# A change to a kernel

A Trainium2 kernel in Tile. Each change is traced through the code before it is run; then its result is given, and at the end why.

## The inputs

From the reference program:

~~~python
kernel_name = 'mk_adj_seq_d2_adj_512_3ed22e'
def setup_inputs(seed: int = 0):
    np.random.seed(seed)
    _w = jnp.asarray
    def _rec_inputs():
        import jax
        import jax.numpy as jnp
        _gk = jax.random.key(seed)
        x = 7.22e-05 + 1 * jax.random.normal(jax.random.fold_in(_gk, 1), (64, 256, 512), jnp.float32)
        _a = jax.random.bernoulli(jax.random.fold_in(_gk, 2), 0.03125, (64, 256, 256))
        _a = jnp.logical_or(_a, jnp.swapaxes(_a, -1, -2))
        _a = jnp.logical_or(_a, jnp.eye(256, dtype=bool))
        _af = _a.astype(jnp.float32)
        adj = _af
        return x, adj
    x, adj = _rec_inputs()
    def _L0_gnn_setup():
        import jax, jax.numpy as jnp
        import numpy as np
        BS, N, H = (8, 2048, 512)
        NEG_INF = -1000000000.0
        LEAKY_SLOPE = 0.01
        key = jax.random.key(seed)
        ks = jax.random.split(key, 8)
        feats = jax.random.normal(ks[0], (BS, N, H), dtype=jnp.float32)
        adj = jax.random.randint(ks[1], (BS, N, N), 0, 2).astype(jnp.float32)
        adj = jnp.maximum(adj, jnp.eye(N, dtype=jnp.float32)[None])
        s = 1.0 / np.sqrt(H)
        return {'feats': feats, 'adj_mat': adj, 'fc_w': jax.random.normal(ks[2], (H, H), dtype=jnp.float32) * s, 'fc_b': jax.random.normal(ks[3], (H,), dtype=jnp.float32) * s, 'q_w': jax.random.normal(ks[4], (1, H), dtype=jnp.float32) * s, 'q_b': jax.random.normal(ks[5], (1,), dtype=jnp.float32) * s, 'k_w': jax.random.normal(ks[6], (1, H), dtype=jnp.float32) * s, 'k_b': jax.random.normal(ks[7], (1,), dtype=jnp.float32) * s}
    _L0_gnn_all = _L0_gnn_setup()
    _L0_gnn_in = {k: v for k, v in _L0_gnn_all.items() if k in ('fc_w', 'fc_b', 'q_w', 'q_b', 'k_w', 'k_b', )}
    del _L0_gnn_all
    def _L1_gnn_setup():
        import jax, jax.numpy as jnp
        import numpy as np
        NUM_HEADS = 8
        EPS = 1e-09
        key = jax.random.key(seed)
        ks = jax.random.split(key, 8)
        B, N, D = (2, 2048, 512)
        s = 1.0 / np.sqrt(D)
        x = jax.random.normal(ks[0], (B, N, D), dtype=jnp.float32)
        adjacency = jax.random.uniform(ks[1], (B, N, N), dtype=jnp.float32)
        W_q = jax.random.normal(ks[2], (D, D), dtype=jnp.float32) * s
        W_k = jax.random.normal(ks[3], (D, D), dtype=jnp.float32) * s
        W_v = jax.random.normal(ks[4], (D, D), dtype=jnp.float32) * s
        b_q = jnp.zeros((D,), jnp.float32)
        b_k = jnp.zeros((D,), jnp.float32)
        b_v = jnp.zeros((D,), jnp.float32)
        w_g = jax.random.normal(ks[5], (2 * D,), dtype=jnp.float32) * (1.0 / np.sqrt(2 * D))
        b_g = jnp.zeros((), jnp.float32)
        return {'x': x, 'adjacency': adjacency, 'W_q': W_q, 'b_q': b_q, 'W_k': W_k, 'b_k': b_k, 'W_v': W_v, 'b_v': b_v, 'w_g': w_g, 'b_g': b_g}
    _L1_gnn_all = _L1_gnn_setup()
    _L1_gnn_in = {k: v for k, v in _L1_gnn_all.items() if k in ('W_q', 'b_q', 'W_k', 'b_k', 'W_v', 'b_v', 'w_g', 'b_g', )}
    del _L1_gnn_all
    return {
        "x": x,
        "adj": adj,
        "L0_gnn_fc_w": _L0_gnn_in["fc_w"],
        "L0_gnn_fc_b": _L0_gnn_in["fc_b"],
        "L0_gnn_q_w": _L0_gnn_in["q_w"],
        "L0_gnn_q_b": _L0_gnn_in["q_b"],
        "L0_gnn_k_w": _L0_gnn_in["k_w"],
        "L0_gnn_k_b": _L0_gnn_in["k_b"],
        "L1_gnn_W_q": _L1_gnn_in["W_q"],
        "L1_gnn_b_q": _L1_gnn_in["b_q"],
        "L1_gnn_W_k": _L1_gnn_in["W_k"],
        "L1_gnn_b_k": _L1_gnn_in["b_k"],
        "L1_gnn_W_v": _L1_gnn_in["W_v"],
        "L1_gnn_b_v": _L1_gnn_in["b_v"],
        "L1_gnn_w_g": _L1_gnn_in["w_g"],
        "L1_gnn_b_g": _L1_gnn_in["b_g"],
    }
~~~

## The kernel

This version passes the check below. Parts that the changes do not touch are left out, as marked.

~~~python
from contextlib import ExitStack
import concourse.bass as bass
import concourse.tile as tile
from concourse import act_sets
from concourse import mybir
from concourse.bass import ts
from concourse.masks import make_identity
from concourse._compat import with_exitstack
F32 = mybir.dt.float32
I32 = mybir.dt.int32
AF = mybir.ActivationFunctionType
ALU = mybir.AluOpType
AX = mybir.AxisListType
ENGINES = {getattr(mybir.EngineType, e) for e in ("PE", "DVE", "Activation", "Pool", "SP")}
P = 128
# ... lines 16 to 38 left out
):
    nc = tc.nc
    NB, N, D = x.shape
    NH = 8
    HD = D // NH
    B = 32
    RS = P // 4
    NC = D // P
    TPG = N // P
    GP = 2
    T = GP * TPG
    TOK = GP * N
    NG = NB // GP
    SCALE = 1.0 / HD**0.5
    HALF = D // 2
# ... lines 54 to 57 left out
    both = [i for i, a in enumerate(act_sets.SETS) if a.name == "natural_log_exp_and_others"]
# ... lines 59 to 69 left out
    def column(src, tag, pool=const, q=nc.sync):
        t = pool.tile([P, NC], F32, tag=tag, name=tag)
        q.dma_start(t, src.rearrange("(c p) -> p c", p=P))
        return t
    def row(src, tag, pool=const):
        n = src.shape[0]
        t = pool.tile([P, n], F32, tag=tag, name=tag)
        nc.sync.dma_start(t, src.unsqueeze(0).to_broadcast([P, n]))
        return t
    def weights(src, tag, pool):
        t = pool.tile([P, NC, D], F32, tag=tag, name=tag)
        nc.sync.dma_start(t, src.rearrange("(c p) d -> p c d", p=P))
        return t
    def transposed_weights(w, pool, take, copy):
        t = pool.tile([P, NC, D], F32, tag="fcT", name="fcT")
        for hc in range(NC):
# ... lines 86 to 88 left out
            copy(t[:, hc, :], pt)
        return t
    wk_row = const.tile([P, D], F32, tag="wk_row", name="wk_row")
    wq_row = const.tile([P, D], F32, tag="wq_row", name="wq_row")
    kqc = const.tile([P, 1], F32, tag="kqc", name="kqc")
    NR, NCHECK = 6, 3
    recip0 = const.tile([P, NG, T], F32, tag="recip0", name="recip0")
    recip1 = const.tile([P, NR, GP, NC, N // B], F32, tag="recip1", name="recip1")
    def fast():
        main = ExitStack()
        with main:
            one = main.enter_context(tc.tile_pool(name="one", bufs=1))
            wts = main.enter_context(tc.tile_pool(name="wts", bufs=1))
            two = main.enter_context(tc.tile_pool(name="two", bufs=2))
# ... lines 103 to 120 left out
            def load_adj(g):
                a_sb = one.tile([P, TPG, GP * N // B, B], F32, tag="adj", name=f"adj_{g}")
                src = af[ts(g, TOK), :].rearrange(
                    "(b r) (j q c) -> q r j b c", r=B, q=P // B, c=B
                )
                for q in range(P // B):
                    nc.sync.dma_start(a_sb[q * B : (q + 1) * B], src[q])
                return a_sb
            def load_x(g):
                x_sb = one.tile([P, T, D], F32, tag="x", name=f"x_{g}")
# ... lines 131 to 141 left out
            fc_nat = one.tile([P, T, D], F32, tag="xT", name="fc_nat")
# ... lines 143 to 149 left out
            rows_0 = rows_of_chunks([q_w[0], k_w[0], fc_b], "rows_0", "oTs")
            x_0 = load_x(0)
# ... lines 152 to 154 left out
            adj_0 = load_adj(0)
# ... lines 156 to 159 left out
            def columns(rows, cols, name):
                n = rows.shape[0]
# ... lines 162 to 167 left out
            wgc_row = row(w_g[D : 2 * D], "wgc_row")
            def rows_of_x():
# ... lines 170 to 175 left out
                rows = one.tile([2, D], F32, tag="junk", name="rows_qk_sb")
                nc.scalar.copy(rows, pr)
                return rows
            def spread_rows(rows):
                for n, dst in enumerate((wq_row, wk_row)):
# ... lines 181 to 185 left out
                    nc.scalar.copy(dst, pt)
            def constant():
                both = two.tile([P, NC], F32, tag="c", name="qk_col")
                part = two.tile([P, 2, T], F32, tag="part", name="qk_fcb")
                nc.vector.tensor_tensor(both, qw_col, kw_col, ALU.add)
                nc.vector.tensor_tensor(both, both, fcb_col, ALU.mult)
                nc.vector.tensor_reduce(part[:, 0, 0:1], both, AX.X, ALU.add)
                pk = bank("pk", False)
                nc.tensor.matmul(
                    pk[:, 0:1], lhsT=part[:, 0, 0:1].to_broadcast([P, P]), rhs=ones[:, 0, 0:1],
                    start=True, stop=True,
                )
                return lambda: nc.vector.scalar_tensor_tensor(
                    kqc, pk[:, 0:1], qb, kb, ALU.add, ALU.add
                )
            def constants_of_projections():
                pc = bank("pc", False)[:, 0:HALF]
                for c in range(NC):
                    for n, (w, o) in enumerate(((wq_sb, 0), (wq_sb, 1), (wv_sb, 0), (wv_sb, 1))):
                        nc.tensor.matmul(
                            pc[ts(n, RS), :], lhsT=fcb_col[:, c : c + 1].to_broadcast([P, RS]),
                            rhs=w[:, c, o * HALF : (o + 1) * HALF],
# ... lines 208 to 210 left out
                rows = two.tile([P, HALF], F32, tag="xt", name="pc_rows")
                nc.scalar.copy(rows, pc)
# ... lines 213 to 222 left out
            def block(w, r, c):
                return w[:, 2 * r : 2 * r + 2, c * HALF : (c + 1) * HALF]
            def blocks_of_weights(w, name):
                a11, a12, a21, a22 = (block(w, f, o) for o, f in ((0, 0), (0, 1), (1, 0), (1, 1)))
                s = wts.tile([P, 3, 2, HALF], F32, tag=f"{name}_s", name=f"{name}_s")
                a_w[name] = {1: a11, 2: a12, 3: s[:, 2], 4: a22, 5: a21, 6: s[:, 0], 7: s[:, 1]}
                return [
                    lambda: nc.vector.tensor_tensor(s[:, 1], a11, a21, ALU.subtract),
                    lambda: nc.vector.tensor_tensor(a21, a21, a22, ALU.add),
# ... lines 232 to 243 stand in the diff
                    return b.rearrange("p (a n m) -> p a n m", a=P // B, m=B)
                def by_chunks(b):
                    return b.rearrange("p (t c n) -> p c t n", t=TPG, c=2)
                def place(b):
                    return b.rearrange("p (n a m) -> p a n m", a=P // B, m=B)
                b11, b12, b21, b22 = (xp[:, f, k] for f, k in ((0, 0), (0, 1), (1, 0), (1, 1)))
                s = one.tile([P, 4, TPG * HALF], F32, tag="tb", name=name)
                given = [by_pieces(b) for b in (b11, b12, b21, b22)]
                t = [place(s[:, n]) for n in range(4)]
                sums = ((given[1], given[0]), (given[3], t[0]), (given[3], given[1]), (given[2], t[1]))
                xc = one.tile([P, 3, TPG * HALF], F32, tag="xT", name=f"{name}_c")
                def issue(n):
                    nc.vector.tensor_tensor(t[n], *sums[n], ALU.subtract)
                def copy(n):
                    nc.scalar.copy(place(xc[:, n]), (given[0], given[2], given[3])[n])
# ... lines 259 to 261 left out
                for n, b in ((1, b11), (2, b21), (3, b22)):
                    blocks[n] = moving(b)
                copies = blocks | {n + 1: by_chunks(xc[:, n]) for n in range(3)}
                return blocks, copies, issue, copy
            class Product:
# ... lines 267 to 269 left out
                def add(self, n, dst, start):
                    a, b = a_w[self.a][n], self.b[n]
                    l, r = (b, a) if self.rows else (a, b)
                    for m in range(2):
                        for k in range(2):
                            o, lk, rk = dst[:, m], l[:, k], r[:, k]
                            if len(rk.shape) == 3:
                                o = o.rearrange("p (t n) -> p t n", t=TPG)
                            elif len(rk.shape) == 4:
                                o = o.rearrange("p (t a m) -> p t a m", t=TPG, m=B)
                            nc.tensor.matmul(
                                o, lhsT=lk[:, ts(m, P)] if len(lk.shape) == 2 else lk[:, m], rhs=rk,
                                start=(start and m == 0 and k == 0), stop=(m == 1 and k == 1),
                                skip_group_check=True,
                            )
                def fresh(self, n):
# ... lines 286 to 292 stand in the diff
                    for m in range(2):
                        nc.scalar.activation(
                            dst[:, m], src[:, m], AF.Identity,
                            bias=self.bias[:, 2 * o + m : 2 * o + m + 1],
                        )
                def keep(self, src, o, n):
                    s = four.tile([P, 2, HALF], F32, tag="s", name=f"{self.name}_s{n}")
# ... lines 300 to 306 stand in the diff
                    if not self.onto:
                        self.s1 = self.keep(self.r, 0, 1)
                        return
                    self.r1 = whole_bank(f"{self.name}_2").rearrange("p (m k) -> p m k", m=2)
                    nc.scalar.copy(self.r1, self.r)
                def p2(self):
# ... lines 313 to 316 left out
                def sum_00(self):
# ... lines 318 to 321 left out
                def p6(self):
                    self.add(6, self.r, False)
                    self.s2 = self.keep(self.r, 1, 2)
                def p7(self):
                    self.r2 = self.fresh(7)
                def p5(self):
                    self.add(5, self.r, False)
                    self.s4 = self.keep(self.r, 1, 4)
                def sum_11(self):
                    self.sum(1, 1, self.r2, self.s4)
                def p3(self):
                    self.add(3, self.r, False)
                    self.read(self.out(0, 1), self.r, 0)
                def p4(self):
                    self.add(4, self.r2, False)
                def sum_10(self):
                    self.sum(1, 0, self.r2, self.s2)
            class Mixed(Product):
                def __init__(self, name, a, b, out, r):
                    super().__init__(name, a, b, out, True)
                    self.recip = r
                def keep(self, src, o, n):
# ... lines 344 to 350 stand in the diff
                    return s
                def sum(self, o, k, src, s):
# ... lines 353 to 359 stand in the diff
                    self.r1 = whole_bank(f"{self.name}_2").rearrange("p (m k) -> p m k", m=2)
                    nc.scalar.copy(self.r1, self.r)
                def p2(self):
                    self.add(2, self.r1, False)
                def sum_00(self):
                    self.sum(0, 0, self.r1, self.out(0, 0))
                def p3(self):
                    self.r3 = self.fresh(3)
                def sum_01(self):
                    self.sum(0, 1, self.r3, self.out(0, 1))
            class Mix:
                def __init__(self, name, a, b, out):
                    self.name, self.a, self.b, self.out = name, a, b, out
                def add(self, n, dst, start):
                    for g in range(GP):
                        for m in range(2):
                            nc.tensor.matmul(
                                dst[:, g, m], lhsT=self.a[n][:, g, ts(m, P)], rhs=self.b[n][:, g],
                                start=(start and g == 0 and m == 0), stop=(g == GP - 1 and m == 1),
                                skip_group_check=True,
                            )
                def fresh(self, n):
                    dst = bank(f"{self.name}_{n}").rearrange("p (g m k) -> p g m k", g=GP, m=2)
                    self.add(n, dst, True)
                    return dst
                def keep(self, src, n):
                    s = four.tile([P, GP, 2, N // 2], F32, tag="s", name=f"{self.name}_s{n}")
                    nc.scalar.copy(s, src)
                    return s
                def sum(self, o, k, src, s):
                    nc.vector.tensor_tensor(self.out(o, k), src, s, ALU.add)
                def p1(self):
                    self.r = self.fresh(1)
                def keep_1(self):
                    self.s1 = self.keep(self.r, 1)
                def p7(self):
                    self.r2 = self.fresh(7)
                def keep_7(self):
                    self.s7 = self.keep(self.r2, 7)
                def p6(self):
                    self.add(6, self.r, False)
                def keep_2(self):
                    self.s2 = self.keep(self.r, 2)
                def p2(self):
                    self.r1 = self.fresh(2)
                def sum_00(self):
                    self.sum(0, 0, self.r1, self.s1)
                def p5(self):
                    self.add(5, self.r, False)
                def sum_11(self):
                    self.sum(1, 1, self.r, self.s7)
                def p4(self):
                    self.add(4, self.r2, False)
                def sum_10(self):
                    self.sum(1, 0, self.r2, self.s2)
                def p3(self):
                    self.add(3, self.r, False)
                def read_3(self):
                    nc.scalar.copy(self.out(0, 1), self.r)
            def dot_rows(src, w_row, init, dst, name):
                junk = one.tile([P, D], F32, tag="junk", name=name)
                nc.vector.tensor_tensor_reduce(
                    out=junk, in0=src, in1=w_row, scale=1.0, scalar=init,
                    op0=ALU.mult, op1=ALU.add, accum_out=dst,
                )
            v_all = one.tile([P, T, D], F32, tag="v", name="v")
# ... lines 426 to 428 left out
            class Group:
# ... lines 430 to 434 left out
                def load_adj(self):
                    self.a = load_adj(self.g)
                def load_x(self):
                    self.x = load_x(self.g)
                def dot_k(self, t):
# ... lines 440 to 443 left out
                def dot_q(self, t):
# ... lines 445 to 447 left out
                def adjt(self, mask=False):
                    g = self.g
                    self.am = two.tile([P, TPG, GP, N], F32, tag="am", name=f"am_{g}")
                    self.e0 = one.tile([P, TPG, GP, N], F32, tag="e0", name=f"e0_{g}")
# ... lines 452 to 454 left out
                    if mask:
                        nc.vector.tensor_scalar(e0, am, 1.0, 1e9, ALU.subtract, ALU.mult)
                def mask(self):
# ... lines 458 to 461 left out
                def add_eps(self):
                    am = self.am.rearrange("p j g i -> p (j g i)")
                    nc.scalar.activation(am, am, AF.Identity, bias=eps)
                def queries(self):
# ... lines 466 to 472 left out
                    nc.scalar.copy(self.qrow, pt)
                def turn_q(self):
                    self.qt = two.tile([P, B], F32, tag="qt", name=f"qt_{self.g}")
                    nc.vector.transpose(self.qt, self.q)
                def spread(self):
# ... lines 478 to 484 left out
                def weights(self, jc):
                    for gr in range(GP):
                        self.logits(jc, gr)
                    self.leaky(jc)
                def logits(self, jc, gr):
# ... lines 490 to 494 left out
                def leaky(self, jc):
# ... lines 496 to 498 left out
                def turn_0(self):
# ... lines 500 to 507 left out
                def part_0(self):
                    nc.vector.tensor_reduce(
                        self.parts_all[:, ALL - TOK // B : ALL],
                        self.es0t.rearrange("p (m c) -> p m c", c=B), AX.X, ALU.add,
                    )
                def recip(self):
# ... lines 514 to 524 left out
                    for q in range(P // B):
                        rows = slice(q * B, (q + 1) * B)
                        nc.scalar.copy(
# ... lines 528 to 530 left out
                def sums(self):
# ... lines 532 to 539 left out
                    self.sms = one.tile([P, P], F32, tag="oTs", name=f"sms_{self.g}")
                    nc.scalar.copy(self.sms, sm)
# ... lines 542 to 547 left out
                def begin_mix(self):
                    g, half = self.g, N // 2
                    self.yT = one.tile([P, NC, TOK], F32, tag="xT", name=f"yT_{g}")
                    self.xs = one.tile([P, 4, GP, HALF], F32, tag="tb", name=f"xs_{g}")
                    self.et = one.tile([P, 3, GP, half], F32, tag="oTs", name=f"et_{g}")
# ... lines 553 to 560 left out
                    es0 = self.es0.rearrange("p (g i n) -> p i g n", g=GP, n=half)
                    xs, et = self.xs, self.et
                    self.sums_x = (
                        (xs[:, 0], self.xb21, self.xb22, ALU.subtract),
                        (xs[:, 1], self.xb11, xs[:, 0], ALU.subtract),
                        (xs[:, 2], self.xb21, self.xb11, ALU.subtract),
                        (xs[:, 3], self.xb12, xs[:, 1], ALU.subtract),
                    )
                    self.sums_e = (
                        (et[:, 0], self.eb12, self.eb11, ALU.subtract),
                        (et[:, 1], self.eb22, et[:, 0], ALU.add),
                        (et[:, 2], self.eb21, et[:, 1], ALU.subtract),
# ... lines 573 to 579 left out
                    yT = self.yT.rearrange("p (f m) (g k n) -> p f k g m n", f=2, g=GP, n=half)
                    self.y = Mix(f"y_{g}", a, b, lambda o, k: yT[:, o, k])
                def sum_x(self, n):
                    dst, l, r, op = self.sums_x[n]
                    nc.gpsimd.tensor_tensor(dst, l, r, op)
                def sum_e(self, n):
                    dst, l, r, op = self.sums_e[n]
                    nc.vector.tensor_tensor(dst, l, r, op)
# ... lines 588 to 598 stand in the diff
                    fp = v_all
                    for t in range(T):
                        pt = bank(f"xTp_{g}_{t}", False)
                        for c in range(NC):
                            nc.tensor.transpose(pt[:, ts(c, P)], self.x[:, t, ts(c, P)], ident)
                        nc.vector.tensor_copy(
                            xT[:, :, ts(t, P)], pt.rearrange("p (c n) -> p c n", c=NC)
# ... lines 606 to 608 left out
                    fcT = transposed_weights(fc_nat, wts, lambda name: bank(name, False), nc.scalar.copy)
                    for t in range(T):
                        self.dot_q(t)
                    def product(t):
                        pp = bank(f"fp_{g}_{t}")
                        for c in range(NC):
                            nc.tensor.matmul(
                                pp, lhsT=xT[:, c, ts(t, P)], rhs=fcT[:, c, :],
                                start=(c == 0), stop=(c == NC - 1),
                            )
                        nc.scalar.copy(fp[:, t, :], pp)
# ... lines 620 to 622 left out
                    for t in range(T):
                        self.dot_k(t)
                    self.adjt(True)
# ... lines 626 to 628 left out
                    self.add_eps()
# ... lines 630 to 634 left out
                    self.sums()
# ... lines 636 to 639 left out
                    self.begin()
                    sums = blocks_of_weights(wv_sb, "v") + blocks_of_weights(fcT, "fc")
                    for t in range(T):
# ... lines 643 to 649 left out
                        for issue in sums[2 * t : 2 * t + 2]:
# ... lines 651 to 655 left out
                        if t > 0:
                            self.x1t(t - 1)
                    self.x1t(T - 1)
# ... lines 659 to 667 stand in the diff
                    self.c = two.tile([P, T], F32, tag="c", name=f"c_{g}")
                    self.qT = one.tile([P, NC, TOK], F32, tag="qT", name=f"qT_{g}")
                    self.kT = one.tile([P, NC, TOK], F32, tag="kT", name=f"kT_{g}")
                    self.v = v_all
                    b, c, self.xsum, self.copy = blocks_of_x1(self.x1T, f"t1b_{g}")
                    self.pv = Product(f"pv_{g}", "v", c, to_v, True, onto=g > 0)
# ... lines 674 to 680 stand in the diff
                    )
                    self.xt = xt
                def put(self, o, k):
                    d = drams.tile([P, TPG * HALF], F32, tag="x1", name=f"xd_{self.g}_{o}{k}")
                    nc.sync.dma_start(d, self.xt)
                    self.d[o, k] = d
                def fetch(self, o, k):
                    src = self.d[o, k].rearrange("(a r) (q n) -> q r a n", r=B, q=P // B)
                    dst = self.x1T[:, o, k].rearrange("(q r) (a n) -> q r a n", r=B, a=P // B)
                    for q in range(P // B):
                        nc.sync.dma_start(dst[q], src[q])
                def x1t(self, t):
                    pt = bank(f"x1Tp_{self.g}_{t}", False)
# ... lines 694 to 704 stand in the diff
                    dot_rows(
                        self.x[:, t, :], wgc_row, 0.0, self.c[:, t : t + 1], f"jc_{self.g}_{t}"
                    )
                def residual(self, gr):
                    tag = ("oTs", "adj")[gr]
                    self.xv = one.tile([P, NC, N], F32, tag=tag, name=f"xv_{self.g}_{gr}")
# ... lines 711 to 719 stand in the diff
                def turn_residual(self, gr):
                    if gr == 0:
                        self.xb = {}
                    pool, tag = (one, "x") if self.g == NG - 1 and gr == 1 else (two, "xb")
                    self.xb[gr] = pool.tile([P, NC * N], F32, tag=tag, name=f"xb_{self.g}_{gr}")
                    nc.vector.transpose(self.xb[gr], self.xv.rearrange("p c i -> p (c i)"))
                def scores(self, u):
                    g, (gr, hg) = self.g, divmod(u, 2)
                    for jc in range(TPG):
# ... lines 729 to 733 left out
                        for pr in range(2):
                            for par in range(2):
                                rows = slice(par * HD, (par + 1) * HD)
                                nc.tensor.matmul(
                                    sc[par][:, pr, :],
                                    lhsT=self.kT[rows, 2 * hg + pr, ts(t, P)],
# ... lines 740 to 745 left out
                def exp(self, u, jc):
# ... lines 747 to 754 left out
                def factor(self, u, jc):
# ... lines 756 to 759 left out
                    )
                def both(self, u):
                    self.esum[u] = one.tile([P, 2, 2, N], F32, tag="es", name=f"es_{self.g}_{u}")
# ... lines 763 to 769 stand in the diff
                        oT = po.rearrange("p (r i) -> p r i", r=2)
                        for pr in range(2):
                            for jc in range(TPG):
                                for par in range(2):
# ... lines 774 to 782 left out
                        nc.scalar.copy(self.oTs[gr][:, hg, :], po)
                def est(self, u):
# ... lines 785 to 788 left out
                    tag = "adj" if u == 3 else "e0"
                    self.turned = one.tile([P, NC * N], F32, tag=tag, name=f"est_{g}_{u}")
                    nc.vector.transpose(self.turned, self.esum[u].rearrange("p a b i -> p (a b i)"))
                def part_of(self, u):
                    nc.vector.tensor_reduce(
                        self.part[:, u % 2, :], self.turned.rearrange("p (m c) -> p m c", c=B),
                        AX.X, ALU.add,
                    )
                def totals_0(self):
# ... lines 798 to 805 left out
                def ratios_0(self):
                    self.rs = recip1[:, (self.g + 1) % NR, 0]
                    nc.vector.reciprocal(self.rs.rearrange("p m b -> p (m b)"), self.tot)
                def totals(self, gr):
# ... lines 810 to 815 left out
                def ratios(self, gr):
                    self.rs = recip1[:, (self.g + 1) % NR, gr]
                    sums = self.all_sums.rearrange("p (a b m) -> p b a m", a=2, b=2)
                    for par in range(2):
                        rows = slice(par * HD, (par + 1) * HD)
                        nc.vector.reciprocal(
                            self.rs[rows].rearrange("p (a n) b -> p a (n b)", a=2), sums[rows, par]
                        )
                def sums_of_e(self, gr):
# ... lines 825 to 836 left out
                    nc.scalar.copy(self.sms1[gr], sm)
                def turn(self, gr):
                    g = self.g
                    self.osb[gr] = one.tile([P, NC * N], F32, tag="osb", name=f"osb_{g}_{gr}")
                    nc.vector.transpose(self.osb[gr], self.oTs[gr].rearrange("p a i -> p (a i)"))
                def ratios_r(self, gr):
# ... lines 843 to 853 left out
                def divide(self, gr):
# ... lines 855 to 862 left out
                def complete(self, gr):
                    nc.vector.tensor_tensor(self.xb[gr], self.osb[gr], self.xb[gr], ALU.add)
                    self.osb[gr] = self.xb[gr]
                def ratios_t(self, gr):
                    self.st = one.tile([P, N], F32, tag="es", name=f"st_{self.g}_{gr}")
                    nc.vector.transpose(self.st, self.sms1[gr])
                def finish(self, gr, hg):
# ... lines 870 to 877 left out
                    nc.vector.transpose(o, self.oTs[gr][:, hg, :])
# ... lines 879 to 882 left out
                    if hg == 1:
                        self.store(gr, gr == 0)
                def store(self, gr, last=False):
                    queues = 2 * (nc.sync, nc.scalar) if last else 4 * (nc.sync,)
                    dst = of[ts(self.g * GP + gr, N), :].rearrange(
                        "(b r) (n q c) -> q r n b c", r=B, q=P // B, c=B
                    )
                    src = self.osb[gr].rearrange("p (n b c) -> p n b c", n=NC, c=B)
                    for q in range(P // B):
                        queues[q].dma_start(dst[q], src[q * B : (q + 1) * B])
            def in_range(lo, hi, name):
                n0, n1 = (hi - lo) * T, (hi - lo) * GP * NC * N // B
                ok = one.tile([P, n0 + n1], F32, tag="junk", name=f"ok_{name}")
                for src, a, b in ((recip0[:, lo:hi].rearrange("p g t -> p (g t)"), 0, n0),
                                  (recip1[:, (lo + 1) % NR : (lo + 1) % NR + hi - lo].rearrange(
                                      "p g a h b -> p (g a h b)"), n0, n0 + n1)):
                    nc.vector.tensor_scalar(ok[:, a:b], src, R_LOW, None, ALU.is_ge)
                    nc.vector.scalar_tensor_tensor(
                        ok[:, a:b], src, R_HIGH, ok[:, a:b], ALU.is_le, ALU.mult
                    )
                okp = const.tile([P, 1], F32, tag=f"okp_{name}", name=f"okp_{name}")
                nc.vector.tensor_reduce(okp, ok, AX.X, ALU.min)
# ... lines 905 to 907 left out
            FIRST = """
                F.features_first
                F.pq.p1 F.pq.keep_1 F.copy:0 F.pk.p1 F.pk.keep_1 F.pv.p1 F.pv.keep_1 F.keys:2 F.keys:3
                F.xsum:0 F.keys:0 F.xsum:1 F.keys:1 X.load_x X.load_adj F.xsum:2 F.pq.p6
                F.pq.p7 F.pq.p2 F.pq.sum_00 F.xsum:3 X.dot_q:0 X.dot_q:1
                F.pq.p5 F.pk.p6 F.pq.sum_11 F.pq.p3 X.dot_q:2 X.dot_q:3 X.turn_q X.spread
                F.pq.p4 F.pq.sum_10 F.copy:1 F.copy:2 X.adjt X.dot_k:0 X.dot_k:1
                F.pk.p7 F.pk.p5 F.pk.sum_11 F.residual:0 X.dot_k:2 F.pk.p2 F.pk.sum_00 X.dot_k:3
                F.turn_residual:0 F.pk.p3 F.pk.p4 F.pk.sum_10 X.mask X.add_eps
                F.pv.p6 F.pv.p7 X.logits:0:0 X.logits:0:1 X.logits:1:0 X.leaky:0 X.logits:1:1
# ... lines 918 to 935 stand in the diff
            def turn_checked():
                checked["row"] = bank("pok", False)[0:1, 0:P]
                nc.tensor.transpose(checked["row"], checked["all"], ident)
            def flag_ready():
                oks = one.tile([1, 2], F32, tag="oks", name="oks")
                nc.vector.tensor_reduce(oks[:, 0:1], checked["row"], AX.X, ALU.min)
                nc.vector.tensor_copy(flag, oks[:, 0:1])
            checked = {}
            def step(d, a, f, n, own):
                f.older = d
                groups = {"D": d, "A": a, "F": f, "X": n}
                pieces = (FIRST if a is None else STEP).split()
                if n is None:
                    pieces = pieces[: pieces.index("F.pk.p4") + 1] + LAST.split()
# ... lines 950 to 961 left out
            with tc.manual_schedule(engines=ENGINES):
# ... lines 963 to 971 left out
                for g in range(NG):
                    n = Group(g + 1) if g + 1 < NG else None
                    def check():
                        if d is not None and d.g % NCHECK == 1:
                            in_range(max(d.g + 1 - NCHECK, 0), d.g + 1, f"{d.g}")
                    own = {
                        "check": check, "check_ranges": check_ranges, "turn_checked": turn_checked,
                        "flag_ready": flag_ready,
# ... lines 980 to 982 left out
    def general(pool):
        w = dict(
            fcb_row=row(fc_b, "fcb_row", pool), bv_row=row(b_v, "bv_row", pool),
            wga_row=row(w_g[0:D], "wga_row", pool), wgc_row=row(w_g[D : 2 * D], "gwgc_row", pool),
# ... lines 987 to 998 left out
        with tc.For_i(0, NG, 1) as g, ExitStack() as stack:
            one = stack.enter_context(tc.tile_pool(name="gone", bufs=1))
# ... lines 1001 to 1005 left out
            def tile_of(shape, name):
                return one.tile([P, *shape], F32, tag=name, name=name)
            tok = bass.ds(g * TOK, TOK)
            x_sb = tile_of([T, D], "gx")
# ... lines 1010 to 1012 left out
            def transposed(src, name):
                dst = tile_of([NC, TOK], name)
                for c in range(NC):
                    pt = bank(f"{name}p{c}")
                    for t in range(T):
                        nc.tensor.transpose(pt[:, ts(t, P)], src[:, t, ts(c, P)], ident)
# ... lines 1019 to 1025 left out
            def dots(src, w_row, init, name):
                dst = tile_of([T], name)
                for t in range(T):
                    junk = tile_of([D], "gjunk")
                    nc.vector.tensor_tensor_reduce(
                        out=junk, in0=src[:, t, :], in1=w_row, scale=1.0, scalar=init,
# ... lines 1032 to 1043 left out
            def softmax(e, sums):
                mx = tile_of([1], "gmx")
                nc.vector.tensor_reduce(mx, e, AX.X, ALU.max, negate=True)
                nc.scalar.activation(e, e, AF.Exp, bias=mx, accum_out=sums)
            xT = transposed(x_sb, "gxT")
# ... lines 1049 to 1051 left out
            fpg = tile_of([T, D], "gfp")
# ... lines 1053 to 1055 left out
            nc.vector.tensor_scalar(neg, a_sb, 1.0, 1e9, ALU.subtract, ALU.mult)
            for t in range(T):
                pf = bank(f"gpf{t}")
                product(pf, lambda c: xT[:, c, ts(t, P)], lambda c: fcT[:, c, :])
                nc.vector.tensor_tensor(fpg[:, t, :], pf, w["fcb_row"], ALU.add)
# ... lines 1061 to 1074 left out
            x1 = tile_of([T, D], "gx1")
            for t in range(T):
# ... lines 1077 to 1082 left out
                nc.vector.scalar_tensor_tensor(
                    x1[:, t, :], po, sm[:, t : t + 1], x_sb[:, t, :], ALU.mult, ALU.add
                )
            x1T = transposed(x1, "gx1T")
            acol = dots(x1, w["wga_row"], w["bg"], "gac")
            ccol = dots(x1, w["wgc_row"], 0.0, "gcc")
# ... lines 1089 to 1097 left out
            kT = tile_of([NC, TOK], "gkT")
            for dst, wt, b, s in (
                (qT, w["wq_sb"], w["bq_col"], SCALE), (kT, w["wk_sb"], w["bk_col"], 1.0)
# ... lines 1101 to 1171 left out
    for i, (shape, dtype) in enumerate(_OUTS):
# ... lines 1173 to 1179 left out
~~~

## The check

Each version is built for the chip and then run in the instruction-level simulator with its race detector on. The run must end, and the outputs must be finite and agree with the reference within bounds. A version can fail by a data race, a semaphore race, a deadlock, NaN or inf, wrong values, a read of memory that it has not written, or a refusal by the build. The simulator fills memory that was never written with NaN and refuses most reads of bytes that still belong to an earlier tile. Tile gives a tile its slot at its first write; tiles of one tag take their slots in the order in which the code first writes them, while other ready work may be reordered; a deadlock over slots is found when the kernel is built.

## Change 1, to the kernel above

~~~diff
--- before.py
+++ after.py
@@ -232,12 +232,19 @@
                     lambda: nc.vector.tensor_tensor(s[:, 0], a21, a11, ALU.subtract),
                     lambda: nc.vector.tensor_tensor(s[:, 2], a12, s[:, 0], ALU.subtract),
                 ]
+            def halves(xT):
+                return xT.rearrange("p (f m) (g k n) -> p f k m g n", f=2, g=GP, n=P)
+            def tiles_of_half(x, k):
+                return x.rearrange("p (g j) d -> p j g d", j=TPG)[:, k]
             def blocks_of_tokens(xT, name):
-                b11, b12, b21, b22 = (block(xT, f, k) for f, k in ((0, 0), (0, 1), (1, 0), (1, 1)))
+                b11, b12, b21, b22 = (
+                    halves(xT)[:, f, k] for f, k in ((0, 0), (0, 1), (1, 0), (1, 1))
+                )
                 s = one.tile([P, 4, 2, N], F32, tag="tb", name=name)
-                sums = ((b12, b11), (b22, s[:, 0]), (b22, b12), (b21, s[:, 1]))
+                t = s.rearrange("p b c (g n) -> p b c g n", g=GP)
+                sums = ((b12, b11), (b22, t[:, 0]), (b22, b12), (b21, t[:, 1]))
                 def issue(n):
-                    nc.vector.tensor_tensor(s[:, n], *sums[n], ALU.subtract)
+                    nc.vector.tensor_tensor(t[:, n], *sums[n], ALU.subtract)
                 return {1: b11, 2: b21, 3: b22, 4: s[:, 3], 5: s[:, 0], 6: s[:, 1], 7: s[:, 2]}, issue
             def blocks_of_x1(xp, name):
                 def by_pieces(b):
@@ -286,7 +293,12 @@
                     dst = bank(f"{self.name}_{n}").rearrange("p (m k) -> p m k", m=2)
                     self.add(n, dst, True)
                     return dst
+                def like(self, src, dst):
+                    if len(dst.shape) == 4:
+                        return src.rearrange("p m (g n) -> p m g n", g=GP)
+                    return src
                 def read(self, dst, src, o):
+                    src = self.like(src, dst)
                     if self.bias is None:
                         nc.scalar.copy(dst, src)
                         return
@@ -300,7 +312,8 @@
                     self.read(s, src, o)
                     return s
                 def sum(self, o, k, src, s):
-                    nc.vector.tensor_tensor(self.out(o, k), src, s, ALU.add)
+                    dst = self.out(o, k)
+                    nc.vector.tensor_tensor(dst, self.like(src, dst), self.like(s, dst), ALU.add)
                 def p1(self):
                     self.r = self.fresh(1)
                 def keep_1(self):
@@ -344,7 +357,7 @@
                     k = n // 4
                     s = four.tile([P, 2, HALF], F32, tag="s", name=f"{self.name}_s{n}")
                     for m in range(2):
-                        nc.scalar.mul(s[:, m], src[:, m], self.recip[:, TPG * k + m : TPG * k + m + 1])
+                        nc.scalar.mul(s[:, m], src[:, m], self.recip[:, TPG * m + k : TPG * m + k + 1])
                     if n == 4:
                         nc.gpsimd.tensor_tensor(self.out(0, k), s, self.out(0, k), ALU.add)
                     nc.gpsimd.tensor_tensor(s, s, self.out(o, k), ALU.add)
@@ -353,7 +366,7 @@
                     dst = self.out(o, k)
                     for m in range(2):
                         nc.vector.scalar_tensor_tensor(
-                            dst[:, m], src[:, m], self.recip[:, TPG * k + m : TPG * k + m + 1],
+                            dst[:, m], src[:, m], self.recip[:, TPG * m + k : TPG * m + k + 1],
                             s[:, m], ALU.mult, ALU.add,
                         )
                 def keep_1(self):
@@ -588,11 +601,13 @@
                 def begin_features(self):
                     g = self.g
                     def of_tokens(src):
-                        return lambda o, k: src[
-                            :, TPG * k : TPG * (k + 1), o * HALF : (o + 1) * HALF
+                        return lambda o, k: tiles_of_half(src, k)[
+                            :, :, o * HALF : (o + 1) * HALF
                         ]
-                    b, self.ysum = blocks_of_tokens(self.yT, f"tb_{g}")
+                    b = {1: block(self.yT, 0, 0)}
                     self.pf = Mixed(f"pf_{g}", "fc", b, of_tokens(self.x), recip0[:, g, :])
+                def begin_sums(self):
+                    self.pf.b, self.ysum = blocks_of_tokens(self.yT, f"tb_{self.g}")
                 def features_first(self):
                     g = self.g
                     xT = one.tile([P, NC, TOK], F32, tag="qT", name=f"xT_{g}")
@@ -659,9 +674,9 @@
                 def begin(self):
                     g = self.g
                     def to(dst):
-                        return lambda o, k: block(dst, o, k)
+                        return lambda o, k: halves(dst)[:, o, k]
                     def to_v(o, k):
-                        return self.v[:, TPG * k : TPG * (k + 1), o * HALF : (o + 1) * HALF]
+                        return tiles_of_half(self.v, k)[:, :, o * HALF : (o + 1) * HALF]
                     self.d = {}
                     self.sc, self.e, self.esum, self.oTs, self.sms1, self.osb = {}, {}, {}, {}, {}, {}
                     self.x1T = one.tile([P, 2, GP, TPG * HALF], F32, tag="x1T", name=f"x1T_{g}")
@@ -674,7 +689,7 @@
                     self.pq = Product(f"pq_{g}", "q", b, to(self.qT), False, bq_col, onto=g > 0)
                     self.pk = Product(f"pk_{g}", "k", b, to(self.kT), False, onto=g > 0)
                 def turn_x(self, o, k):
-                    x1 = self.x[:, TPG * k : TPG * (k + 1), o * HALF : (o + 1) * HALF]
+                    x1 = tiles_of_half(self.x, k)[:, :, o * HALF : (o + 1) * HALF]
                     xt = two.tile([P, TPG * HALF], F32, tag="xt", name=f"xt_{self.g}_{o}{k}")
                     nc.vector.transpose(
                         xt.rearrange("p (q n m) -> p n q m", q=P // B, m=B), x1
@@ -694,11 +709,11 @@
                     for c in range(NC):
                         nc.tensor.transpose(pt[:, ts(c, P)], self.x[:, t, ts(c, P)], ident)
                     for f in range(2):
-                        x1T = self.x1T[:, f, t // TPG].rearrange(
+                        x1T = self.x1T[:, f, t % TPG].rearrange(
                             "p (a t c m) -> p t c a m", a=P // B, t=TPG, m=B
                         )
                         nc.scalar.copy(
-                            x1T[:, t % TPG],
+                            x1T[:, t // TPG],
                             pt[:, ts(f, HALF)].rearrange("p (c a m) -> p c a m", c=2, m=B),
                         )
                 def keys(self, t):
@@ -711,9 +726,9 @@
                     for c in range(NC):
                         nc.scalar.activation(
                             self.xv[:, c].rearrange("p (t a m) -> p t a m", t=TPG, m=B),
-                            self.x1T[:, c // 2, gr].rearrange(
-                                "p (a t c m) -> p c t a m", a=P // B, t=TPG, m=B
-                            )[:, c % 2],
+                            self.x1T[:, c // 2].rearrange(
+                                "p j (a t c m) -> p c t j a m", a=P // B, t=GP, m=B
+                            )[:, c % 2, gr],
                             AF.Identity,
                             bias=bv_col[:, c : c + 1],
                         )
@@ -763,7 +778,8 @@
                     nc.vector.tensor_tensor(self.esum[u], self.e[u, 0], self.e[u, 1], ALU.add)
                 def attend(self, gr):
                     g = self.g
-                    tag = "adj" if g == NG - 1 and gr == 0 else "oTs"
+                    tag = ("adj", "oTs") if g == NG - 1 else ("oTs", "kT")
+                    tag = tag[gr]
                     self.oTs[gr] = one.tile([P, 2, 512], F32, tag=tag, name=f"oTs_{g}_{gr}")
                     for hg in range(2):
                         po = bank(f"oT_{g}_{gr}_{hg}")
@@ -918,18 +934,43 @@
                 F.pv.p5 F.pv.p2 F.pv.sum_11 X.leaky:1 F.pv.p3 F.pv.p4 F.pv.sum_00 F.pv.sum_10
             """
             STEP = """
-                F.begin_mix F.sum_x:0 F.sum_e:3 F.sum_e:4 F.sum_e:0 F.turn_0 F.sum_x:1 F.sum_e:1 F.part_0 F.sum_x:2 F.sum_e:2 F.sum_x:3 A.scores:0 A.exp:0:0 A.exp:0:1 A.factor:0:0 A.factor:0:1 A.both:0 A.scores:1 A.exp:1:0 A.exp:1:1 A.factor:1:1 A.scores:2 A.exp:2:0 A.exp:2:1 A.scores:3 A.exp:3:0 A.exp:3:1 F.y.p1 F.y.keep_1 F.y.p7 F.y.keep_7 F.y.p6 F.y.keep_2 F.y.p2 F.y.sum_00 F.y.p5 F.y.sum_11 F.y.p4 F.y.sum_10 F.recip D.ratios:1 D.divide:1 F.y.p3 F.y.read_3 F.begin_features F.ysum:0 F.ysum:1 F.pf.p1 F.pf.keep_1 F.ysum:2 F.pf.p3 F.ysum:3 F.pf.p2 F.pf.sum_00 F.pf.p6 F.pf.p7 F.pf.p5 F.pf.sum_11 F.pf.sum_01 F.begin F.turn_x:0:0 F.put:0:0 F.turn_x:1:1 F.fetch:0:0 F.put:1:1 F.turn_x:0:1 A.factor:1:0 A.factor:2:0 A.factor:2:1 A.factor:3:1 A.factor:3:0 A.est:0 A.both:1 A.part_of:0 A.residual:1 A.attend:0 A.est:1 D.complete:1 A.part_of:1 A.turn:0 F.put:0:1 A.attend:1 F.copy:0 F.fetch:0:1 A.totals_0 A.ratios_0 F.pf.p4 F.fetch:1:1 F.pf.sum_10 F.pq.p1 F.turn_x:1:0 F.put:1:0 F.fetch:1:0 A.both:2 F.xsum:0 F.pq.keep_1 F.keys:2 F.pk.p1 F.pk.keep_1 F.xsum:1 F.xsum:2 F.keys:3 A.est:2 D.store:1 F.keys:0 A.divide:0 F.pv.p1 F.keys:1 F.pv.keep_1 F.pq.p6 F.pq.p7 F.pq.p2 A.complete:0 X.load_x F.pq.sum_00 A.part_of:2 F.pq.p5 F.pq.sum_11 F.pk.p6 F.copy:2 F.xsum:3 A.turn_residual:1 F.pq.p3 F.pq.p4 A.both:3 X.load_adj X.dot_q:0 X.dot_q:1 F.pq.sum_10 X.dot_q:2 F.copy:1 X.dot_q:3 X.turn_q A.turn:1 X.dot_k:0 F.pk.p7 F.pk.p5 F.pk.sum_11 X.dot_k:1 X.adjt F.pk.p2 X.mask F.pk.p3 F.pk.p4 X.spread X.dot_k:2 X.dot_k:3 check F.pv.p6 A.est:3 F.pk.sum_00 F.pv.p7 X.logits:1:1 F.pv.p5 F.residual:0 F.pv.p2 F.pk.sum_10 A.part_of:3 X.add_eps X.logits:0:0 X.logits:0:1 F.pv.sum_11 F.pv.p3 X.leaky:0 X.logits:1:0 X.leaky:1 F.pv.sum_00 A.store:0 F.turn_residual:0 F.pv.p4 F.pv.sum_10
+                F.begin_mix F.sum_x:0 F.sum_e:3 F.sum_e:4 F.sum_e:0 F.turn_0 F.sum_x:1
+                F.sum_e:1 F.part_0 F.sum_x:2 F.sum_e:2 F.sum_x:3 A.scores:0 A.exp:0:0
+                A.exp:0:1 A.factor:0:0 A.factor:0:1 A.both:0 A.scores:1 A.exp:1:0 A.exp:1:1
+                A.factor:1:1 A.scores:2 A.exp:2:0 A.exp:2:1 A.scores:3 A.exp:3:0 A.exp:3:1
+                F.y.p1 F.y.keep_1 F.y.p2 F.y.sum_00 F.y.p6 F.y.keep_2 F.y.p7 F.y.keep_7
+                F.y.p5 F.y.sum_11 F.recip D.ratios:1 F.begin_features F.pf.p1 F.pf.keep_1
+                F.y.p3 F.y.read_3 F.y.p4 F.y.sum_10 F.begin_sums F.ysum:0 F.ysum:1 F.pf.p3
+                F.ysum:2 F.ysum:3 F.pf.p6 F.pf.p2 F.pf.sum_00 F.pf.p5 F.pf.sum_01 F.pf.p7
+                F.pf.sum_11 D.divide:1 F.begin F.turn_x:0:0 F.put:0:0 F.turn_x:1:1
+                F.fetch:0:0 F.put:1:1 F.turn_x:0:1 A.factor:1:0 A.factor:2:0 A.factor:2:1
+                A.factor:3:1 A.factor:3:0 A.est:0 A.both:1 A.part_of:0 A.residual:1
+                A.attend:0 A.est:1 D.complete:1 A.part_of:1 A.turn:0 F.put:0:1 A.attend:1
+                F.copy:0 F.fetch:0:1 A.totals_0 A.ratios_0 F.pf.p4 F.fetch:1:1 F.pf.sum_10
+                F.pq.p1 F.turn_x:1:0 F.put:1:0 F.fetch:1:0 A.both:2 F.xsum:0 F.pq.keep_1
+                F.keys:2 F.pk.p1 F.pk.keep_1 F.xsum:1 F.xsum:2 F.keys:3 A.est:2 D.store:1
+                F.keys:0 A.divide:0 F.pv.p1 F.keys:1 F.pv.keep_1 F.pq.p6 F.pq.p7 F.pq.p2
+                A.complete:0 X.load_x F.pq.sum_00 A.part_of:2 F.pq.p5 F.pq.sum_11 F.pk.p6
+                F.copy:2 F.xsum:3 A.turn_residual:1 F.pq.p3 F.pq.p4 A.both:3 X.load_adj
+                X.dot_q:0 X.dot_q:1 F.pq.sum_10 X.dot_q:2 F.copy:1 X.dot_q:3 X.turn_q
+                A.turn:1 X.dot_k:0 F.pk.p7 F.pk.p5 F.pk.sum_11 X.dot_k:1 X.adjt F.pk.p2
+                X.mask F.pk.p3 F.pk.p4 X.spread X.dot_k:2 X.dot_k:3 check F.pv.p6 A.est:3
+                F.pk.sum_00 F.pv.p7 X.logits:1:1 F.pv.p5 F.residual:0 F.pv.p2 F.pk.sum_10
+                A.part_of:3 X.add_eps X.logits:0:0 X.logits:0:1 F.pv.sum_11 F.pv.p3
+                X.leaky:0 X.logits:1:0 X.leaky:1 F.pv.sum_00 A.store:0 F.turn_residual:0
+                F.pv.p4 F.pv.sum_10
             """
             LAST = """
                 F.pk.sum_00 F.pk.sum_10 F.residual:0 A.store:0 F.turn_residual:0 A.est:3
-                A.part_of:3 F.pv.p6 F.scores:2 F.exp:2:0 F.exp:2:1 F.scores:3 F.exp:3:0 F.exp:3:1 F.scores:0 F.exp:0:0 F.exp:0:1 F.scores:1 F.exp:1:0 F.exp:1:1 F.pv.p7
-                A.totals:1 F.pv.p5 F.pv.p3 F.residual:1 F.factor:2:0 F.factor:2:1
-                F.factor:3:0 F.factor:3:1 F.factor:0:0 F.factor:0:1 F.factor:1:0 F.pv.sum_11
-                A.ratios:1 F.factor:1:1 A.divide:1 A.complete:1 A.store:1 F.turn_residual:1
-                F.sums_of_e:1 F.sums_of_e:0 F.attend:1 F.ratios_t:1 F.ratios_r:1
-                F.ratios_t:0 F.ratios_r:0 F.pv.p2 check_ranges F.pv.sum_00 F.pv.p4
-                turn_checked F.finish:1:0 F.pv.sum_10 F.finish:1:1 F.attend:0 flag_ready
-                F.finish:0:0 F.finish:0:1
+                A.part_of:3 F.pv.p6 F.scores:2 F.exp:2:0 F.exp:2:1 F.scores:3 F.exp:3:0
+                F.exp:3:1 F.scores:0 F.exp:0:0 F.exp:0:1 F.scores:1 F.exp:1:0 F.exp:1:1
+                F.pv.p7 A.totals:1 F.pv.p5 F.pv.p3 F.residual:1 F.factor:2:0 F.factor:2:1
+                F.factor:3:0 F.factor:3:1 F.factor:0:0 F.pv.sum_11 F.pv.p2 F.factor:0:1
+                F.pv.p4 F.factor:1:0 F.pv.sum_00 A.ratios:1 F.factor:1:1 F.pv.sum_10
+                F.sums_of_e:1 F.sums_of_e:0 A.divide:1 A.complete:1 A.store:1
+                F.turn_residual:1 F.attend:1 F.ratios_t:1 F.ratios_r:1 F.ratios_t:0
+                F.ratios_r:0 check_ranges turn_checked F.finish:1:0 F.finish:1:1 F.attend:0
+                flag_ready F.finish:0:0 F.finish:0:1
             """
             def check_ranges():
                 in_range(NG - NCHECK, NG, "last")
~~~

### Trace

1. The hunks, in order. Sizes: N=256, D=512, NC=4, GP=2, TPG=2, T=4, TOK=512, HALF=256, NG=32.
   - `halves`, `tiles_of_half`, `blocks_of_tokens`: views of yT and the token tiles; tag "tb".
   - `like`, `read`, `sum` in `Product`: 4-D destinations.
   - `Mixed`: recip column `TPG*m+k` in place of `TPG*k+m`.
   - `begin_features`: `b = {1: block(self.yT, 0, 0)}`; `begin_sums` replaces `pf.b` later.
   - `begin`, `turn_x`, `x1t`, `residual`: the second half index becomes the tile within a graph.
   - `attend`: tags "oTs"/"kT", or "adj"/"oTs" in the last group.
   - STEP and LAST: reordered, with `F.begin_sums` added.

2. `halves`: `"p (f m) (g k n) -> p f k m g n"` with g=2, n=128 gives k=2. `[:, 0, 0]` is chunks 0 and 1, columns 0..127 and 256..383. `[:, 0, 1]` is columns 128..255 and 384..511. `Mix.out` uses `"p (f m) (g k n) -> p f k g m n"` with n=half=128, so both give (f, k) the same columns. In `Product.add` with rows, `l[:, k]` of a half is [P, 2, 128], so `lk[:, m]` picks graph m. For the difference tile s, `t` splits `(g n)`, and `ts(m, P)` of a flat 256 again picks graph m. These agree.

3. Recip: half k, part m is now graph m, tile k, that is t = 2m+k. `TPG * m + k` gives 0, 2 for k=0 and 1, 3 for k=1. `tiles_of_half(x, k)` takes `(g j)` at j=k, tiles k and 2+k. They match.

4. `like` and `sum`: for qT/kT, `halves(dst)[:, o, k]` is [P,2,2,128]; a bank [P,2,256] becomes [P,2,2,128]. For v the destination is [P,2,256], three dims, and src is left alone. With bias, `dst[:, m]` and `src[:, m]` are both [P,2,128]. `keep` passes a three-dim s. All operands remain on the Vector or Scalar engine, which the Trainium skill permits to read PSUM. Closed.

5. `x1t`: t=0 goes to k=0, place 0; t=1 to k=1, place 0; t=3 to k=1, place 1. Token order inside a half is graph 0 then graph 1, matching `halves`. `residual`: view `"p j (a t c m) -> p c t j a m"`, `[:, c % 2, gr]` gives [P, j, a, m] = [P,2,4,32], written to `(t a m)`, so j is the tile of graph gr. `turn_x` keeps its [P,2,256] input shape. Closed.

6. `attend`: is the "kT" slot free for oTs_1? A.scores:0..3 read A's kT earlier in STEP, before A.attend:1. F's kT is first written by a pk sum; A.turn:1 reads oTs[1] before `F.pk.sum_11`. The order of first writes is A.kT, A.oTs_1, F.kT, and each release is issued ahead of the next write. 1024 floats fit the 2048-float slot. In the last group, "adj" and "oTs" are taken at attend:0 and attend:1, after residual:0/1 have been turned. No cycle shows.

7. STEP's new feature order: `F.y.p2 F.y.sum_00`, later `F.y.p5 F.y.sum_11`, then `F.begin_features F.pf.p1 F.pf.keep_1`, and only after these `F.y.p3 F.y.read_3 F.y.p4 F.y.sum_10 F.begin_sums`. The old order put begin_features after read_3, when all of yT stood. Which bytes exist at pf.p1? `sum_00` has written out(0,0): chunks 0,1, columns 0..127 and 256..383. `sum_11` has written out(1,1): chunks 2,3, columns 128..255 and 384..511. Nothing else of yT is written by the printed methods.

8. What does pf.p1 read? It calls `fresh(1)` in `Product`, so `a, b = a_w[self.a][1], self.b[1]` with b set by `b = {1: block(self.yT, 0, 0)}`. `block` returns `w[:, 2 * r : 2 * r + 2, c * HALF : (c + 1) * HALF]`, so chunks 0,1 and columns 0..255. That is the old graph-0 half, not `halves(yT)[:, 0, 0]`.
   - m=0, k=0: `l[:, 0]` is [P,256], two dims, so `lk[:, ts(0, 128)]`: columns 0..127 of chunk 0, written by sum_00.
   - m=0, k=1: the same columns of chunk 1, written.
   - m=1, k=0: `ts(1, 128)`: columns 128..255 of chunk 0. These belong to out(0,1).
   - m=1, k=1: columns 128..255 of chunk 1, the same block.

9. Does anything write out(0,1) sooner? Its only printed writer is `read_3`: `nc.scalar.copy(self.out(0, 1), self.r)`, two pieces after pf.keep_1. yT is a fresh tile, `one.tile([P, NC, TOK], ..., tag="xT")`, and begins at the sum_00 write. Before it the slot held the previous group's `xc` ([P,3,512], tag "xT"), covering floats 0..1535; chunk 0 columns 128..255 are floats 128..255 and chunk 1's are 640..767, inside that older tile. So the matmul of m=1 takes bytes that this yT tile has never received.

10. Could the order of the engines save it? A dependency can hold a reader only behind earlier-issued writers; read_3 is issued after pf.p1 and would instead wait for this read. The schedule is manual over all engines. `begin_sums` changes `pf.b` only after p1 has been issued, so it arrives too late.

11. Were the read allowed, the values would also be wrong: P1 part m=1 would carry graph 0, tile 1 where the other products carry graph 1, and p1 seeds the sums. That is met later than the read itself. No race follows, since the later write is ordered behind the read.

12. Remaining orderings, briefly: ysum:0..3 follow sum_10 and y.p4, so "tb" (xs) is past its readers and all of yT is written. LAST puts pv.p2, p4 and both sums before attend. D.divide:1 moves to before F.begin, ahead of D.complete:1.

13. Forecast: the view changes are mutually consistent, but `block(self.yT, 0, 0)` in begin_features was left in the old layout while pf.p1 moved ahead of read_3. On every schedule the first STEP iteration should have TensorE read columns 128..255 of yT chunks 0 and 1 before any write, over another tile's bytes. Refusal of that read is expected first, ahead of the wrong values.

Verdict before the run: it reads memory that it has not written, or goes out of bounds (chance of passing: 3 in 100).

### Result

The version read memory that it had not written, or went out of bounds.

~~~text
RuntimeError: Attempt to read data for sbuf tensor yT_1_605 (id: 92) accessed memory that's potentially conflicting with
  - t1b_0_c_357 (line 261, id: 59)
~~~

## Trying a fix

Steps 7 to 10 found this fault: in `yT_1`, `pf.p1` reads columns 128..255 through `block(self.yT, 0, 0)`, where `t1b_0_c`, group 0's `xc`, formerly held tag "xT". The repair must supply the new half, whose columns `sum_00` has written.

~~~diff
--- before.py
+++ after.py
@@ -605,5 +605,5 @@
                             :, :, o * HALF : (o + 1) * HALF
                         ]
-                    b = {1: block(self.yT, 0, 0)}
+                    b = {1: halves(self.yT)[:, 0, 0]}
                     self.pf = Mixed(f"pf_{g}", "fc", b, of_tokens(self.x), recip0[:, g, :])
                 def begin_sums(self):
~~~

The view now covers chunks 0 and 1, columns 0..127 and 256..383, exactly what `y.sum_00` wrote. Its slice per chunk is [P, 2, 128], so `lk[:, m]` selects graph m, as in the other products. It adds no tile. The remaining risk is a fault the refusal hid: slot or bank order in the new STEP and LAST, or the "kT" tag in `attend`. The printed orders look consistent, so a pass is likely. Chance of passing: 89 in 100.

The patched version passed the check.

The pass confirms that the one changed line removes the refused read and that no other fault shows in the simulator; the patched version was not run on a chip. It cures the fault: `F.pf.p1` keeps its place ahead of `F.y.read_3`, and no order is added. Nothing of the change is given up, and the printed code shows no other place to mend. No run tested any of the other hunks alone.

## Why change 1 failed

The rule that decides is that a product may read only columns whose writes are issued ahead of it, so that it can be made to wait for them; the code and the check's refusal both bear it out. The kernel before was safe because `F.begin_features` followed `F.y.read_3`, and its halves were whole graphs. On a chip the matmul would take stale `xc` data into the features, so harm follows from the code (not run).

The trace in hindsight. Steps 7 to 9 decided it and hold: two of four yT blocks exist at `F.pf.p1`, and the m=1 operand lies outside them. Recounted: `xc` is 3 × 512 = 1536 floats, and chunk 1's columns are 512 + 128 = 640 to 767. The second fault of step 11, mismatched tokens for m=1, comes from the same line, and the patched version does not have it. The pass settles, for the check, the doubts about the "kT" slot, the recip columns and the reordered LAST. Step 12's remark on readers of `xs` rested partly on left-out lines naming the blocks of `Mix`.

To carry over. When a change redefines how a buffer is split and also moves a consumer ahead of some of its writers, check each remaining use of the old split: intersect the columns it reads with the columns written by that point of the schedule.
